# A change to a kernel

A Trainium2 kernel in raw Bass. Each change is traced through the code before it is run; then its result is given, and at the end why.

## The inputs

From the reference program:

~~~python
kernel_name = 'mk_xattn_ffn_d1_seqx_r2_6bf6b0'
~~~

The reference program's inputs, by name, type and shape:

~~~text
x: float32 [32, 512, 512]
ctx_1024: float32 [32, 512, 512]
L0_ffn_W_exp: float32 [512, 2048]
L0_ffn_b_exp: float32 [2048]
L0_ffn_up_weights: float32 [11, 1024, 2, 2]
L0_ffn_up_bias: float32 [2048]
L0_ffn_down_weights: float32 [11, 1024, 2, 2]
L0_ffn_W_con: float32 [2048, 512]
L0_ffn_b_con: float32 [512]
L0_ffn_down_bias: float32 [512]
~~~

## The kernel

This version passes the check below. Parts that the changes do not touch are left out, as marked.

~~~python
import concourse.bass as bass
from concourse import mybir
from contextlib import ExitStack
def xattn_ffn_program(nc, x_in, ctx_in, w_exp, b_exp, up_w, up_bias, down_w, w_con, b_con, down_bias, out):
    f32 = mybir.dt.float32
    f32r = mybir.dt.float32r
    i32 = mybir.dt.int32
    ALU = mybir.AluOpType
    ACT = mybir.ActivationFunctionType
    P = 128
    B, S, D = x_in.shape
    H = w_exp.shape[1]
    KD = D // P
    KH = H // P
    LOW = 7
    HIGH = up_w.shape[0] - LOW
# ... lines 17 to 31 left out
    NX = 16
# ... lines 33 to 50 left out
    with es:
        def sb(name, shape, dt=f32, stack=es):
            return stack.enter_context(nc.sbuf_tensor(name, shape, dt))
        def sem(name):
            return es.enter_context(nc.semaphore(name))
# ... lines 56 to 58 left out
        wcon = sb("wcon", [P, KH, D], stack=fold)
# ... lines 60 to 63 left out
        sel = sb("sel", [P, HIGH + 2, 2, P], stack=fold)
# ... lines 65 to 69 left out
        csrc_b = sb("csrc_b", [P, 32 * P], f32r, stack=over)
# ... lines 71 to 74 left out
        top_sel = sb("top_sel", [P, 4, 2, P], f32r, stack=over)
# ... lines 76 to 100 left out
        ident = sb("ident", [P, P])
# ... lines 102 to 116 left out
        hc_up = scr[:, 0:HIGH * PAIRS * 4].rearrange("p (s m e) -> p s m e", s=HIGH, m=PAIRS)
        same_e = scr[:, 128:128 + E]
        bias_rows = scr[0:2 * KH, 256:256 + P]
        bcol = scr[:, 384:384 + 2 * KH]
# ... lines 121 to 138 left out
        ps = [es.enter_context(nc.psum_tensor(f"ps{i}", [P, 512], f32)) for i in range(8)]
        ps_a, ps_b, ps_c, ps_yb = ps[0:4]
        ps_ya = ps[4:8]
        end_bank = (ps_yb, ps_a, ps_c, ps_b)
        ps_f = ps[5:8]
# ... lines 144 to 146 left out
        bias_loaded = sem("bias_loaded")
        wexp_loaded = [sem(f"wexp_loaded{c}") for c in range(4)]
        wcon_loaded = [sem("wcon_low_loaded"), sem("wcon_high_loaded")]
# ... lines 150 to 164 left out
        coef_lo = sem("coef_lo")
        coef_spread = sem("coef_spread")
        path_product = sem("path_product")
        low_matrix_ready = sem("low_matrix_ready")
        high_matrix_ready = sem("high_matrix_ready")
        bcol_turned = sem("bcol_turned")
        bcol_kept = sem("bcol_kept")
# ... lines 172 to 184 left out
        top_spread = sem("top_spread")
# ... lines 186 to 246 left out
        FOLD += [("turn_low", q, "act") for q in range(KH // 4)]
        FOLD += [("back", k, "act") for k in range(KH)]
        FOLD += [("low_dn", k, "split" if k % 2 else "act") for k in range(KH)]
        kept_count, kept_so_far = [], {"act": 0, "dve": 0}
        for _, _, who in FOLD:
            who = "dve" if who == "split" else who
            kept_so_far[who] += 1
            kept_count.append((who, kept_so_far[who]))
        def wait_kept(eng, kind, i):
            who, count = kept_count[fold_at(kind, i)]
            eng.wait_ge(fold_kept[who], count)
        def fold_at(kind, i):
            return [(a, b) for a, b, _ in FOLD].index((kind, i))
        def src_place(stage):
            n = 4 * KH << stage
            return (P // 2) >> stage, n - 4 * KH, n
        LOW_PLACE = [(0, 448), (0, 384), (0, 256), (0, 0), (1, 0), (2, 0)]
        HIGH_PLACE = [(4, 448), (4, 384), (4, 256), (4, 0)]
        LOWS = LOW - 1
        WHOLE = range(2)
        PARTED = range(LOWS - 2, LOWS)
        PARTS = len(PARTED) + 1
        PLAIN = range(len(WHOLE), PARTED[0])
        def low_part(dn, stage, lane):
            rows, off, n = src_place(stage)
            return low_parts[dn][lane:lane + rows, off:off + n].rearrange("q (b x) -> q b x", b=2)
        def low_whole(dn, stage):
            rows, off, n = src_place(stage)
            return low_src[dn][0:rows, off:off + n].rearrange("q (x b) -> q b x", b=2)
        def parts_zero(dn):
            first, last = src_place(PARTED[0])[1], sum(src_place(PARTED[-1])[1:])
# ... lines 278 to 283 stand in the diff
            lanes, outer = coef.shape[0], coef.shape[1]
            return eng.tensor_tensor(out=cur.rearrange("p (o a l) -> p o a l", o=outer, a=2),
                                     in0=prev.rearrange("p (o l) -> p o l", o=outer).unsqueeze(2)
                                     .to_broadcast([lanes, outer, 2, 1 << stage]), in1=coef, op=ALU.mult)
        def top_part(dn, lane):
# ... lines 289 to 295 stand in the diff
        def kept(kind, i, bank):
            whole = bank[:, :]
            if kind == "WT":
                return WT[:, i, :], whole
            if kind == "low_up":
                return low_folded[:, i, :], whole
            if kind == "high_up":
                return w1_columns(W1f, i), whole.rearrange("p (c k e) -> p c k e", c=KD, e=E)
            if kind == "turn_high":
                return HX[:, 1, 4 * i:4 * i + 4, :].rearrange("p a b -> p (a b)"), whole
            if kind == "high_dn":
                return Zd[:, :, i:H:R], whole.rearrange("p (c m) -> p c m", c=KD)
            if kind == "turn_low":
                return LX[:, 1, 4 * i:4 * i + 4, :].rearrange("p a b -> p (a b)"), whole
            assert kind == "back"
            return wcon[:, i, :], whole
        def w2_slot(i):
            slot = W2_USE[i][0]
            if slot in W2_W1F:
                return w2s[:, W2_W1F[slot]:W2_W1F[slot] + 2, :]
            pos, part = W2_XOP[slot]
            return xop[:, pos, part, :, :]
        def w2_space_free(eng, i):
            slot, use = W2_USE[i]
            if use:
                eng.wait_ge(w2_stored[slot], use * NX)
            elif slot in W2_W1F:
                eng.wait_ge(w1_lo, NG * (W2_W1F[slot] % NP + 1))
            elif W2_XOP[slot][0] == 6:
                eng.wait_ge(w1_stored[0][0], NP // 2 * NX)
                eng.wait_ge(w1_stored[0][1], NP // 2 * NX)
# ... lines 327 to 351 left out
        def load_coefs(eng, weights, dn):
            eng.dma_start(low_rows[dn], weights[0:len(WHOLE)].rearrange("s (k n) a b -> k s (n a b)", k=KH))\
               .then_inc(low_loaded[dn], NX)
            for stage in range(len(WHOLE), LOWS):
# ... lines 356 to 359 left out
        LOW_LOADS = 1 + LOWS - len(WHOLE)
# ... lines 361 to 363 left out
        def load_high(eng, weights, dn):
            for b in range(HIGH):
                rows, off, n = src_place(b)
                top = KH >> (b + 1)
                src = weights[LOW + b].rearrange("(i l e n) x y -> i e l (n x y)", i=top, e=E, n=R)
                dst = high_src[dn][0:rows, off:off + n].rearrange("q (l n) -> q l n", l=1 << b)
                for i in range(top):
# ... lines 371 to 375 left out
                eng.dma_start(out_rows[g, end * 2 + 1][:, j, :], xs[end % 2][Q * g:Q * g + Q, J + j, :])\
                  .then_inc(out_stored, NX)
        turned_out = kv[:, :, :].rearrange("p j d -> p (j d)").rearrange("p (c q n) -> p c q n", q=G, n=P)
        def move_xT(eng, h, q, moved):
            for g in range(G):
                eng.dma_start(raw[Q * q:Q * q + Q, h, :, g * P:(g + 1) * P],
                              turned_out[Q * g:Q * g + Q, :, q, :]).then_inc(moved, NX)
        @block.sync
        def _(sp):
            def load_tokens(dst, h, rows, t, loaded):
                for g in range(G):
                    sp.dma_start(dst[Q * g:Q * g + Q, J * h:J * h + J, :], rows[g, t]).then_inc(loaded, NX)
            wexp_src = w_exp.rearrange("(c p) h -> p c h", p=P)
            def load_wexp(q):
                part = slice(q * H // 4, (q + 1) * H // 4)
                sp.dma_start(wexp[:, :, part], wexp_src[:, :, part]).then_inc(wexp_loaded[q], NX)
            for q in range(4):
                load_wexp(q)
            load_tokens(kv, 0, ctx_rows, 0, ctx_loaded[0])
            load_high(sp, up_w, 0)
            load_tokens(xs[0], 0, x_rows, 0, x_loaded[0])
            load_tokens(xs[0], 1, x_rows, 1, x_loaded[1])
            for k in range(KH):
                who, count = kept_count[fold_at("low_up", k)]
                sp.wait_ge(fold_kept[who], count)
                sp.dma_start(up_dram[k], low_folded[:, k, :]).then_inc(up_stored, NX)
            load_top(sp, down_w, 1)
            up_src = up_dram.rearrange("k (e r) d -> (k e) (r d)", e=E)
            sp.wait_ge(up_stored, KH * NX)
            for q in range(4):
                cols = slice(q * R * D // 4, (q + 1) * R * D // 4)
# ... lines 407 to 413 stand in the diff
            def load_w1(n, slot):
                sp.dma_start(w1r[:, slot, :, :].rearrange("p a n -> p (a n)").bitcast(f32), w1_dram[n])\
                  .then_inc(w1_loaded[slot], NX)
            def load_w2(p, first=False):
                if first:
                    for k in (p, p + NP):
                        slot, use = W2_USE[k]
                        sp.wait_ge(w2_stored[slot], (use + 1) * NX)
                sp.dma_start(w2r[:, p % 2, :, :, :].rearrange("p k a d -> p (k a d)").bitcast(f32),
                             w2_dram[p].rearrange("p k a d -> p (k a d)")).then_inc(w2_loaded[p % 2], NX)
            def store_w1(n):
                p = W1_ORDER[n]
                for g, (m0, m1) in enumerate(GROUPS):
                    sp.wait_ge(w1_lo, NG * n + g + 1)
                    sp.dma_start(w1_dram[p * NM + m0:p * NM + m1].rearrange("m p n -> p m n"),
                                 w1_stage(n, g).rearrange("p m a n -> p m (a n)").bitcast(f32))\
                      .then_inc(w1_store_of(n, g)[0], NX)
            def store_w2(k):
                who, count = kept_count[fold_at("low_dn", k)]
                sp.wait_ge(fold_kept[who], count)
                sp.dma_start(w2_dram[k % NP, :, k // NP].rearrange("p a d -> p (a d)"),
                             w2_slot(k).rearrange("p a d -> p (a d)").bitcast(f32)).then_inc(w2_stored[W2_USE[k][0]], NX)
            sp.wait_ge(xn_turned, J)
            move_xT(sp, 0, 0, xT_moved[0])
            move_xT(sp, 0, 1, xT_moved[0])
            store_w1(0)
            store_w1(1)
            store_w1(2)
            store_w1(3)
            store_w1(4)
            store_w1(5)
# ... lines 445 to 477 left out
            def body(u, par, first, last):
                go = not last
                for p in range(NP):
# ... lines 481 to 507 left out
                    elif not (last and p >= NP - 1):
# ... lines 509 to 517 left out
        def _(pool):
            nc.gpsimd.memset(ident[:, :], 0.0).then_inc(ident_zero, 1)
            pool.wait_ge(ident_zero, 1)
            nc.gpsimd.affine_select(out=ident[:, :], in_=ident[:, :], compare_op=ALU.not_equal, fill=1.0, base=0,
                                    pattern=[[-1, P]], channel_multiplier=1).then_inc(ident_ready, 1)
            pool.wait_ge(sel_zero, 1)
            def choose(a, stage):
                rows = (P // 2) >> stage
                for bit in range(2):
                    v = a[0:rows, bit, :].rearrange("q (a b) -> q a b", b=1 << stage)
                    nc.gpsimd.affine_select(out=v, in_=v, compare_op=ALU.not_equal, fill=1.0, base=bit,
                                            pattern=[[-1, P >> stage], [0, 1 << stage]], channel_multiplier=2)\
                        .then_inc(sel_ready, 1)
            def choose_high(b):
                top = KH >> (b + 1)
                for bit in range(2):
                    v = sel[0:E * top, b, bit, :].rearrange("q (i t l e) -> q i t l e", t=2, l=1 << b, e=E)[:, :, bit]
                    nc.gpsimd.affine_select(out=v, in_=v, compare_op=ALU.not_equal, fill=1.0, base=0,
                                            pattern=[[-E, top], [0, 1 << b], [-1, E]], channel_multiplier=1)\
                        .then_inc(sel_ready, 1)
            nc.gpsimd.memset(sel_parts[:, :, :, :].bitcast(f32), 0.0).then_inc(sel_padded, 1)
            nc.gpsimd.memset(top_sel[:, :, :, :].bitcast(f32), 0.0).then_inc(sel_padded, 1)
            pool.wait_ge(sel_zero, 2)
            for stage in reversed(PARTED):
                choose(part_choice[:, stage - PARTED[0]], stage)
            v = top_choice[0:Q].rearrange("q o b (h m) -> q o b h m", h=2)
            for bit in range(2):
                nc.gpsimd.affine_select(out=v[:, :, bit, bit, :], in_=v[:, :, bit, bit, :], compare_op=ALU.not_equal,
                                        fill=1.0, base=0, pattern=[[-1, 4], [0, P // 2]], channel_multiplier=1)\
                    .then_inc(top_sel_ready, 1)
            for stage in reversed(PLAIN):
                choose(sel[:, HIGH + stage - PLAIN[0]], stage)
# ... lines 550 to 552 left out
            for b in range(HIGH):
# ... lines 554 to 556 left out
            pool.wait_ge(bias_loaded, 4 * NX)
# ... lines 558 to 561 left out
            def high_matrix(dn):
                pool.wait_ge(path_product, ALL_DONE if dn else UP_DONE)
                pool.wait_ge(mask_ready, 1)
                if dn:
                    pool.wait_ge(coef_spread, ALL_DONE)
# ... lines 567 to 635 left out
            for bit in range(HIGH):
                v = yb.rearrange("p (h s l) -> p h s l", s=2, l=1 << bit)
                c = hc_up[:, bit, :, :].rearrange("p (h l) e -> p h l e", l=1 << bit)
                tt = ybt.rearrange("p e (h l) -> p e h l", l=1 << bit)
# ... lines 640 to 647 left out
            nc.gpsimd.tensor_tensor(out=gelu_bias[:, :], in0=yb, in1=bcol[:, KH:2 * KH], op=ALU.add)\
# ... lines 649 to 662 left out
            for g in range(G):
                pool.dma_start(out_rows[g, end * 2], xs[end % 2][Q * g:Q * g + Q, 0:J, :]).then_inc(last_stored, NX)
        @block.scalar
        def _(act):
            load_coefs(act, up_w, 0)
            load_top(act, up_w, 0)
            act.dma_start(bias_rows[0:KH, :], b_exp.rearrange("(k p) -> k p", p=P)).then_inc(bias_loaded, NX)
            act.dma_start(bias_rows[KH:2 * KH, :], up_bias.rearrange("(k p) -> k p", p=P)).then_inc(bias_loaded, NX)
            def fold_step(kind, i):
                n = fold_at(kind, i)
                bank = ps_f[n % 3]
                if kind == "low_dn":
                    act.wait_ge(fold_made, n + 1)
                    w2_space_free(act, i)
                    act.activation(w2_slot(i)[:, 0, :], bank[:, :], ACT.Copy).then_inc(hi_split, 1)
                    if i % 2:
                        act.wait_ge(hi_taken, i // 2 + 1)
                        act.activation(w2_slot(i - 1)[:, 1, :], ps_f[(n - 1) % 3][:, :], ACT.Copy)\
                           .then_inc(fold_kept["act"], 1)
                elif FOLD[n][2] == "act":
                    act.wait_ge(fold_made, n + 1)
                    act.activation(*kept(kind, i, bank), ACT.Copy).then_inc(fold_kept["act"], 1)
            def square(u, h):
                act.wait_ge(ctx_loaded[h], (u + 1) * (G * NX))
                act.activation(ctx_rows_of(h), ctx_rows_of(h), ACT.Square).then_inc(squared, 1)
            def coefs_hi(dn, stage):
                act.wait_ge(low_loaded[dn], LOW_LOADS * NX)
                act.wait_ge(parts_zeroed[dn], 1)
                act.activation(low_part(dn, stage, 0), low_whole(dn, stage), ACT.Copy).then_inc(coef_hi, 1)
            def weights_hi(n, groups=range(NG)):
                if n == 0:
# ... lines 694 to 700 stand in the diff
                    stored, count = w1_store_of(n, g)
                    wait(act, stored, count * NX)
                    act.activation(w1_stage(n, g)[:, :, 0, :], w1_group(n, g), ACT.Copy).then_inc(w1_hi, 1)
            def tokens_hi(u, m, first):
                if not first:
                    act.wait_ge(m_done, u * PER + (m + 1 - NM))
                if first and m == 0:
                    act.wait_ge(first_moved[0], FIRST_MOVES * NX)
                if m in (0, 1):
                    act.wait_ge(xT_moved[0], moved_by(u))
                elif m == 5:
                    if first:
                        act.wait_ge(first_moved[1], FIRST_MOVES * NX)
                    act.wait_ge(xT_moved[1], moved_by(u))
                else:
                    act.wait_ge(xsum_ready, u * 4 + {3: 1, 4: 2, 2: 3, 6: 4}[m])
                act.activation(xop[:, XPOS[m], 0, :, :], x_source(m), ACT.Copy).then_inc(xhi_ready, 1)
            def top_hi(dn):
                act.wait_ge(top_loaded[dn], NX)
                act.wait_ge(top_zeroed, dn + 1)
                act.activation(top_part(dn, 0), top_whole(dn), ACT.Copy).then_inc(coef_hi, 1)
            act.wait_ge(ident_ready, 1)
            act.activation(scr[:, 1016:1024], ident[:, 0:8], ACT.Gelu)
            for k in range(KH):
                if k == KH // 2:
                    for stage in PARTED:
                        coefs_hi(0, stage)
                    top_hi(0)
                    act.dma_start(bias_row[:, :], b_con.partition_broadcast(P)).then_inc(bias_loaded, NX)
# ... lines 730 to 752 stand in the diff
            weights_hi(0, (2,))
            for r in range(3):
                fold_step("high_dn", r)
            act.activation(yb, ps[4][:, 256:256 + KH], ACT.Copy).then_inc(yb_kept, 1)
            weights_hi(1)
            for r in range(3, 8):
                fold_step("high_dn", r)
            weights_hi(2)
            for r in range(8, 12):
                fold_step("high_dn", r)
            weights_hi(3)
            for r in range(12, R):
                fold_step("high_dn", r)
            weights_hi(4)
            for q in range(KH // 4):
                fold_step("turn_low", q)
            for k in range(4):
                fold_step("back", k)
            weights_hi(5)
            for k in range(4, 10):
                fold_step("back", k)
            weights_hi(6)
            for k in range(10, KH):
                fold_step("back", k)
            tokens_hi(0, 0, True)
            for k in range(2):
                fold_step("low_dn", k)
            tokens_hi(0, 1, True)
            for k in range(2, 6):
                fold_step("low_dn", k)
# ... lines 783 to 798 left out
            def body(u, par, first, last):
                def copy(p, i, bank, m):
                    act.wait_ge(m_done, u * PER + (p * NM + m + 1))
                    act.activation(st[:, i, :], bank[:, :], ACT.Copy).then_inc(copied, 1)
# ... lines 803 to 812 left out
                def round_g(p, q, n):
# ... lines 814 to 816 left out
                    act.activation(ghi[:, p % 2, q, :], g32[:, q, :], ACT.Copy).then_inc(ghi_ready, 1)
                for p in range(NP):
# ... lines 819 to 821 left out
                    if p == 1 and first:
                        square(u + 1, 0)
# ... lines 824 to 845 left out
                    if p == 0 and not first and not last:
                        square(u + 1, 0)
                    if p == 1 and not last:
                        square(u + 1, 1)
# ... lines 850 to 860 left out
                        round_g(p, 3, 4)
                    if ahead:
                        tokens_hi(u + 1, 5, False)
            supers(act, body)
            for j in range(J):
                store_last_row(act, j, (2, 3))
        @block.vector
        def _(dve):
            nc.vector.memset(HX[0:Q, 0, 0:12, :], 0.0).then_inc(sel_zero, 1)
            nc.vector.memset(sel[:, :, :, :], 0.0).then_inc(sel_zero, 1)
            nc.vector.memset(decay[:, :], DECAY).then_inc(const_base, 1)
            nc.vector.memset(keep[:, :], -1).then_inc(const_base, 1)
            nc.vector.memset(carry[:, :], 0.0).then_inc(carry_saved, 1)
            nc.vector.memset(parts_zero(0), 0.0).then_inc(parts_zeroed[0], 1)
            nc.vector.memset(top_parts[0].bitcast(f32), 0.0).then_inc(top_zeroed, 1)
            dve.wait_ge(const_base, 2)
            nc.vector.memset(decay[:, :].rearrange("p (b i) -> p b i", i=Q)[:, :, 0:1], 0.0).then_inc(const_ready, 1)
            nc.vector.memset(keep[:, STEPS_PER_BATCH - 1:T:STEPS_PER_BATCH], 0).then_inc(const_ready, 1)
            dve.wait_ge(ident_ready, 1)
            nc.vector.reduce_sum(same_e, ident[:, :].rearrange("p (k e) -> p e k", e=E), axis=mybir.AxisListType.X)\
                .then_inc(mask_ready, 1)
            def spread_view(a, first, stage, outer):
                order = "p (o a l) -> p o a l"
                if not first and stage in WHOLE:
                    order = "p (l a o) -> p o a l"
                if not first and stage >= PARTED[0]:
                    order = "p (o l a) -> p o a l"
                return a.rearrange(order, o=outer, a=2, l=1 << stage)
            def path_products(dn, first, stages, places, full, spare, outer):
                prev = None
                for stage in range(stages):
# ... lines 892 to 898 stand in the diff
                    else:
                        dve.wait_ge(path_product, spreads(dn, first + stage - 1))
                        banks = max(1, n // 512)
                        m = n // banks
                        for c in range(banks):
                            coef = spread_view(ps[bank + c][:, col:col + m], first, stage, outer // banks)
                            last = path_stage(nc.vector, cur[:, c * m:(c + 1) * m],
                                              prev[:, c * m // 2:(c + 1) * m // 2], coef, stage)
                    last.then_inc(path_product, 1)
                    prev = cur
            def lane_rows(dn):
                dve.wait_ge(low_loaded[dn], LOW_LOADS * NX)
                for stage in WHOLE:
                    n = 1 << stage
                    src = low_rows[dn][:, stage, :].rearrange("k (q n b) -> k n q b", n=2 * n, b=2)
                    to = low_lanes[dn][:, 2 * n - 2:4 * n - 2, :].rearrange("k n (q b m) -> k n q b m", b=2, m=n)
                    for m in range(n):
                        nc.vector.tensor_copy(to[:, :, :, :, m], src).then_inc(lanes_ready, 1)
            def coefs_lo(dn, stages=PARTED):
                for stage in stages:
                    i = stage - PARTED[0]
                    dve.wait_ge(coef_hi, dn * PARTS + i + 1)
                    nc.vector.tensor_tensor(out=low_part(dn, stage, Q), in0=low_whole(dn, stage),
                                            in1=low_part(dn, stage, 0).bitcast(f32), op=ALU.subtract)\
                        .then_inc(coef_lo, 1)
            def top_lo(dn):
                dve.wait_ge(coef_hi, dn * PARTS + PARTS)
                nc.vector.tensor_tensor(out=top_part(dn, Q), in0=top_whole(dn), in1=top_part(dn, 0).bitcast(f32),
                                        op=ALU.subtract).then_inc(coef_lo, 1)
            def low_products(dn):
                if dn:
                    dve.wait_ge(low_matrix_ready, 1)
# ... lines 931 to 938 stand in the diff
            def high_products(dn):
                if dn:
                    dve.wait_ge(high_matrix_ready, 1)
                path_products(dn, LOWS, HIGH, HIGH_PLACE, high_full, high_half, R)
            def fold_step(kind, i):
                n = fold_at(kind, i)
                bank = ps_f[n % 3]
                if kind == "low_dn":
                    if i % 2 == 0:
                        return
                    dve.wait_ge(hi_split, i + 1)
                    nc.vector.tensor_tensor(out=w2_slot(i)[:, 1, :], in0=bank[:, :], in1=w2_slot(i)[:, 0, :].bitcast(f32),
                                            op=ALU.subtract).then_inc(fold_kept["dve"], 1)
                elif FOLD[n][2] == "dve":
                    dve.wait_ge(fold_made, n + 1)
                    nc.vector.tensor_copy(*kept(kind, i, bank)).then_inc(fold_kept["dve"], 1)
            def weights_lo(n):
                for g, (m0, m1) in enumerate(GROUPS):
                    dve.wait_ge(w1_hi, NG * n + g + 1)
                    nc.vector.tensor_tensor(out=w1_stage(n, g)[:, :, 1, :], in0=w1_group(n, g),
                                            in1=w1_stage(n, g)[:, :, 0, :].bitcast(f32), op=ALU.subtract).then_inc(w1_lo, 1)
            turned = kv[:, :, :].rearrange("p j d -> p (j d)").rearrange("p (b j i) -> p b j i", j=J, i=Q)
            def scan_chunk(t, h, j):
                n = t * J + j
                rows = ctx_rows_of(h)[:, j, :]
                if j == 0:
                    dve.wait_ge(squared, t + 1)
                if j:
                    dve.wait_ge(gate_turned, n)
                else:
                    wait(dve, xn_turned, t * J)
# ... lines 970 to 1033 left out
                    dve.wait_ge(x1_ready, t * J + J)
                dve.wait_ge(xn_ready, n + 1)
                nc.vector.transpose(turned[:, :, j, :], xn).then_inc(xn_turned, 1)
            def tokens_lo(u, m):
                dve.wait_ge(xhi_ready, u * NM + (XPOS[m] + 1))
                nc.vector.tensor_tensor(out=xop[:, XPOS[m], 1, :, :], in0=x_source(m),
                                        in1=xop[:, XPOS[m], 0, :, :].bitcast(f32), op=ALU.subtract).then_inc(xlo_ready, 1)
            def token_sum(u, i, first=False):
                r11, r12 = raw[:, 0, 0:2, :], raw[:, 1, 0:2, :]
                r21, r22 = raw[:, 0, 2:4, :], raw[:, 1, 2:4, :]
                if i == 0:
                    if first:
                        dve.wait_ge(first_moved[1], FIRST_MOVES * NX)
                    dve.wait_ge(xT_moved[1], moved_by(u))
                    dve.wait_ge(xlo_ready, u * NM + 1)
                if i in (1, 2, 3):
                    dve.wait_ge(xsum_ready, u * 4 + i)
                if i == 2:
                    dve.wait_ge(xlo_ready, u * NM + (XPOS[3] + 1))
                out, a, b = ((r11, r12, r11), (r12, r22, r12), (r11, r22, r11), (r21, r21, r11))[i]
                nc.vector.tensor_tensor(out=out, in0=a, in1=b, op=ALU.subtract).then_inc(xsum_ready, 1)
            for k in range(KH // 4):
                fold_step("WT", k)
            dve.wait_ge(sel_padded, 2)
            dve.wait_ge(sel_ready, 2 * len(PARTED))
            nc.vector.tensor_copy(sel_parts[0:Q], part_choice[0:Q]).then_inc(sel_rounded, 1)
            lane_rows(0)
            nc.vector.tensor_copy(sel_parts[Q:2 * Q], part_choice[0:Q]).then_inc(sel_rounded, 1)
            coefs_lo(0)
            dve.wait_ge(top_sel_ready, 2)
            for lane in (0, Q):
# ... lines 1065 to 1080 stand in the diff
                gate(0, 0, xs[0], j)
            means1(1)
            top_lo(1)
            low_products(1)
            high_products(1)
            for j in range(J):
                normalise(0, 0, xs[0], j)
            top_products(1)
            scan_chunk(1, 1, 0)
            scan_chunk(1, 1, 1)
            scan_chunk(1, 1, 2)
            weights_lo(0)
            weights_lo(1)
            scan_chunk(1, 1, 3)
            gate(1, 1, xs[0], 0)
            weights_lo(2)
            gate(1, 1, xs[0], 1)
            gate(1, 1, xs[0], 2)
            weights_lo(3)
            gate(1, 1, xs[0], 3)
            weights_lo(4)
            normalise(0, 1, xs[0], 0, first=True)
            normalise(0, 1, xs[0], 1, first=True)
            weights_lo(5)
            normalise(0, 1, xs[0], 2, first=True)
            normalise(0, 1, xs[0], 3, first=True)
            weights_lo(6)
            tokens_lo(0, 0)
            for k in range(2):
                fold_step("low_dn", k)
            tokens_lo(0, 1)
# ... lines 1112 to 1143 left out
            def body(u, par, first, last):
                x, nxt = xs[par], xs[1 - par]
                def take_b(p, j):
                    if p >= 0:
                        add_b(u, p, x, j)
                    elif not first:
                        add_b(u - 1, p + NP, nxt, j)
                def block_sum(p, n, bank, i, m):
# ... lines 1152 to 1156 left out
                    nc.vector.tensor_tensor(out=by_chunk(g32[:, q, :]), in0=by_token(bank[:, :]),
# ... lines 1158 to 1270 left out
            for j in range(J):
                finish_end(j)
            for j in range(J):
                add_b_end(j)
        @block.tensor
        def _(pe):
            pe.wait_ge(ident_ready, 1)
            def spread(dn):
                def stage_spread(src, place, stage, choice, order):
                    rows, off, n = src_place(stage)
                    bank, col = place
                    v = src[0:rows, off:off + n].rearrange(order, o=KH, a=2, b=2)
                    for bit in range(2):
                        last = nc.tensor.matmul(ps[bank][:, col:col + n // 2], sel[0:rows, choice, bit, :],
                                                v[:, :, :, :, bit], start=(bit == 0), stop=(bit == 1))
                    last.then_inc(coef_spread, 1)
                def whole_spread(place, stage):
                    bank, col = place
                    n = 2 << stage
                    for i in range(n):
                        at = col + i * KH
                        last = nc.tensor.matmul(ps[bank][:, at:at + KH], low_lanes[dn][:, n - 2 + i, :], ident[0:KH, 0:KH],
                                                start=True, stop=True)
                    last.then_inc(coef_spread, 1)
                def parted_spread(place, stage):
                    rows, off, n = src_place(stage)
                    bank = place[0]
                    for c in range(n // 1024):
                        for bit in range(2):
                            at = off + bit * (n // 2) + c * 512
                            last = nc.tensor.matmul(ps[bank + c][:, :], sel_parts[:, stage - PARTED[0], bit, :],
# ... lines 1302 to 1317 stand in the diff
                        if dn:
                            pe.wait_ge(path_product, max(stage, 3) + 1)
                        if stage in WHOLE:
                            pe.wait_ge(lanes_ready, 3 * dn + 2 * stage + 1)
                            whole_spread(LOW_PLACE[stage], stage)
                        elif stage in PARTED:
                            i = stage - PARTED[0]
                            pe.wait_ge(sel_rounded, 2)
                            pe.wait_ge(coef_lo, dn * PARTS + i + 1)
                            parted_spread(LOW_PLACE[stage], stage)
                        else:
                            pe.wait_ge(sel_ready, 2 * (LOWS - stage))
                            stage_spread(low_src[dn], LOW_PLACE[stage], stage, HIGH + stage - PLAIN[0], "q (o l a b) -> q o a l b")
                def high(stages):
                    pe.wait_ge(high_loaded[dn], HIGH_LOADS * NX)
                    pe.wait_ge(sel_ready, 2 * (len(PARTED) + len(PLAIN) + HIGH))
                    if dn:
                        pe.wait_ge(path_product, UP_DONE)
                    for b in stages:
                        stage_spread(high_src[dn], HIGH_PLACE[b], b, b, "q (l o a b) -> q o a l b")
                return low, high, top
            def fold_step(kind, i):
                n = fold_at(kind, i)
                bank = ps_f[n % 3]
                if n >= 3:
                    who, count = kept_count[n - 3]
                    pe.wait_ge(fold_kept[who], count)
                if kind == "low_up":
                    nc.tensor.matmul(bank[:, :], LX[:, 0, i, :], WT[:, i, :], start=True, stop=True)\
                        .then_inc(fold_made, 1)
                    return
                if kind == "low_dn":
                    wait_kept(pe, "back", i)
                    nc.tensor.matmul(bank[:, :], LX[:, 1, i, :], wcon[:, i, :], start=True, stop=True)\
                        .then_inc(fold_made, 1)
                    if i % 2:
                        pe.wait_ge(neg_ident_ready, 1)
                        pe.wait_ge(hi_split, i)
                        nc.tensor.matmul(ps_f[(n - 1) % 3][:, :], neg_ident[:, :], w2_slot(i - 1)[:, 0, :],
                                         start=False, stop=True, skip_group_check=True).then_inc(hi_taken, 1)
                    return
                for c in range(4):
                    o = bank[:, c * P:(c + 1) * P]
                    block_c = slice(c * P, (c + 1) * P)
                    if kind == "WT":
                        last = nc.tensor.transpose(o, wexp[:, c, i * P:(i + 1) * P], ident[:, :])
                    elif kind == "high_up":
                        last = nc.tensor.matmul(o, Z[:, i, block_c], HX[:, 0, i, :], start=True, stop=True)
                    elif kind == "turn_high":
                        last = nc.tensor.transpose(o, HX[:, 1, 4 * i + c, :], ident[:, :])
                    elif kind == "high_dn":
                        last = nc.tensor.matmul(o, wcon[:, i, block_c], HX[:, 1, i, :], start=True, stop=True)
                    elif kind == "turn_low":
                        last = nc.tensor.transpose(o, LX[:, 1, 4 * i + c, :], ident[:, :])
                    elif kind == "back":
                        last = nc.tensor.transpose(o, Zd[:, c, i * P:(i + 1) * P], ident[:, :])
                last.then_inc(fold_made, 1)
            spread_low, spread_high, spread_top = spread(0)
            spread_low_dn, spread_high_dn, spread_top_dn = spread(1)
            for k in range(KH):
                if k == KH // 2:
                    spread_low(range(LOWS))
# ... lines 1380 to 1406 stand in the diff
            last.then_inc(bias_low, 1)
            pe.wait_ge(high_matrix_ready, 2)
            for q in range(R // 4):
                fold_step("turn_high", q)
            for r in range(R):
                if r % (R // 2) == 0:
                    pe.wait_ge(wcon_loaded[r // (R // 2)], NX)
                wait_kept(pe, "turn_high", r // 4)
                fold_step("high_dn", r)
            pe.wait_ge(low_matrix_ready, 2)
            for q in range(KH // 4):
                fold_step("turn_low", q)
            pe.wait_ge(yb_kept, 1)
            wait_kept(pe, "high_dn", R - 2)
            wait_kept(pe, "high_dn", R - 1)
            for k in range(KH):
                fold_step("back", k)
            wait_kept(pe, "turn_low", KH // 4 - 1)
            for k in range(KH):
                fold_step("low_dn", k)
            wait_kept(pe, "low_dn", KH - 2)
            wait_kept(pe, "low_dn", KH - 1)
            def product(u, p, m, first):
                n = p * NM + m
                slot = n % RING
                if p == 0:
                    pe.wait_ge(xlo_ready, u * NM + (XPOS[m] + 1))
                if first and n < NM:
                    pe.wait_ge(w1_lo, NG * (NP - 1) + [m0 <= m < m1 for m0, m1 in GROUPS].index(True) + 1)
                else:
                    pe.wait_ge(w1_loaded[slot], u * (PER // RING * NX) + (n // RING + (slot == RING - 1)) * NX)
# ... lines 1438 to 1449 left out
                bank = (ps_b, ps_a, ps_b, ps_c, ps_b, ps_c, ps_b)[m]
                opens = m in (0, 1, 3)
                terms = [(w, v, c) for c in range(2) for w, v in ((0, 0), (0, 1), (1, 0))]
                for i, (w, v, c) in enumerate(terms):
                    last = nc.tensor.matmul(bank[:, :], w1r[:, slot, w, c * P:(c + 1) * P], xop[:, XPOS[m], v, c, :],
# ... lines 1455 to 1457 left out
            def down_a(u, p, part, first):
# ... lines 1459 to 1467 left out
                for j in js:
                    for i, (g, w) in enumerate(terms_of):
# ... lines 1470 to 1473 left out
            def down_b(u, p, j, first):
# ... lines 1475 to 1478 left out
                for kk in range(2):
                    q = (2, 1)[kk]
                    for i, (g, w) in enumerate(terms_of):
# ... lines 1482 to 1484 left out
            def body(u, par, first, last):
                def before(p, part, j):
                    if p:
                        if part is not None:
# ... lines 1489 to 1491 left out
                    elif not first:
                        if part is not None:
# ... lines 1494 to 1517 left out
            for j in range(J):
# ... lines 1519 to 1524 left out
                for kk in range(2):
                    q = (2, 1)[kk]
                    for i, (g, w) in enumerate(terms_of):
# ... lines 1528 to 1548 left out
~~~

## The check

Each version is built for the chip and then run in the instruction-level simulator with its race detector on. The run must end, and the outputs must be finite and agree with the reference within bounds. A version can fail by a data race, a semaphore race, a deadlock, NaN or inf, wrong values, a read of memory that it has not written, or a refusal by the build. The simulator fills memory that was never written with NaN and refuses most reads of bytes that still belong to an earlier tile. The race detector takes semaphore waits and drains, with what follows from them, as order. Queue order serves between TensorE's matmuls and transposes, except in the row-tile case below; on another engine it does not order a compute instruction's write after an earlier compute instruction's read, whatever the distance. It also counts as data races, when nothing orders them, two engines on one PSUM bank and 32-partition quadrant, reads included; two matmuls from different row tiles of one tiling mode into one bank and quadrant; and two Pool instructions in which different Q7 cores both read or both write the same 16 partitions, the cores being counted from each operand's start partition. A wait on an engine's compute instruction covers its earlier compute instructions. Most reads of SBUF or PSUM bytes last written under another tensor's name are refused, padding included.

## Change 1, to the kernel above

~~~diff
--- before.py
+++ after.py
@@ -278,6 +278,9 @@
             return low_parts[dn][:, first:last].bitcast(f32)
         def spreads(dn, stage):
             return dn * (LOWS + HIGH) + stage + 1
+        SPREAD_ORDER = (list(range(LOWS + HIGH)), [*range(PARTED[0]), *range(LOWS, LOWS + HIGH), *PARTED])
+        def spread_count(dn, stage):
+            return dn * (LOWS + HIGH) + SPREAD_ORDER[dn].index(stage) + 1
         UP_DONE = LOWS + HIGH
         ALL_DONE = 2 * UP_DONE
         def path_stage(eng, cur, prev, coef, stage):
@@ -289,7 +292,9 @@
             return top_parts[dn][lane:lane + 4].rearrange("q (b x) -> q b x", b=2)
         def top_whole(dn):
             return top_src[dn][0:4].rearrange("q (x b) -> q b x", b=2)
-        TOP_PLACE = (0, 1, 2, 3)
+        TOP_PLACE = ((4, 0, 1, 2), (0, 1, 2, 3))
+        TOPS = len(TOP_PLACE[0])
+        TOP_FREED = (None, PARTED[0] - 1, PARTED[0], LOWS - 1)
         def w1_columns(w, r):
             return w[:, :, :, r:P:R].rearrange("p k c e -> p c k e")
         Zd = Z[:, :, :].rearrange("p a b -> p (a b)").rearrange("p (c h) -> p c h", c=KD)
@@ -407,7 +412,8 @@
                 sp.dma_start(flat(Z[:, :, :])[:, cols], up_src[:, cols]).then_inc(z_loaded[q], NX)
             load_tokens(raw[:, 1, :, :], 0, ctx_rows, 1, ctx_loaded[1])
             wcon_src = w_con.rearrange("(k e r) d -> (k e) (r d)", e=E, r=R)
-            sp.wait_ge(coef_spread, spreads(1, LOWS - 1))
+            sp.wait_ge(coef_spread, spread_count(1, PARTED[0] - 1))
+            sp.wait_ge(coef_lo, PARTS + len(PARTED))
             for part in range(2):
                 cols = slice(part * R * D // 2, (part + 1) * R * D // 2)
                 sp.dma_start(flat(wcon[:, :, :])[:, cols], wcon_src[:, cols]).then_inc(wcon_loaded[part], NX)
@@ -694,7 +700,7 @@
                     act.wait_ge(bias_low, 1)
                     wait_kept(act, "high_up", R - 1)
                 if n == 1:
-                    act.wait_ge(top_spread, 2)
+                    act.wait_ge(top_spread, 2 * TOPS)
                 for g in groups:
                     if g == 2:
                         act.wait_ge(wsum_ready, 4 * n + 4)
@@ -730,23 +736,22 @@
                     act.dma_start(bias_tmp, down_bias.partition_broadcast(P)).then_inc(bias_loaded, NX)
                     for stage in PARTED:
                         coefs_hi(1, stage)
-                if k == 3 * KH // 4:
-                    square(0, 0)
                 fold_step("WT", k)
             for k in range(KH):
                 fold_step("low_up", k)
+                if k == 1:
+                    square(0, 0)
             top_hi(1)
             act.dma_start(hc_up, up_w[LOW:LOW + HIGH].rearrange("s (m p) a b -> p s m (a b)", p=P))\
                .then_inc(coef_loaded, NX)
             for r in range(R):
                 fold_step("high_up", r)
-                if r == 3:
+                if r == 9:
                     square(0, 1)
                     act.wait_ge(coef_spread, ALL_DONE)
                     act.activation(neg_ident[:, :], ident[:, :], ACT.Copy, scale=-1.0).then_inc(neg_ident_ready, 1)
-                if r == 12:
-                    act.wait_ge(bcol_turned, 1)
-                    act.activation(bcol, ps[4][:, 256:256 + 2 * KH], ACT.Copy).then_inc(bcol_kept, 1)
+            act.wait_ge(bcol_turned, 1)
+            act.activation(bcol, ps[4][:, 256:256 + 2 * KH], ACT.Copy).then_inc(bcol_kept, 1)
             weights_hi(0, (0, 1))
             for q in range(R // 4):
                 fold_step("turn_high", q)
@@ -892,7 +897,7 @@
                     n = outer << (stage + 1)
                     cur = (full if (stages - 1 - stage) % 2 == 0 else spare)[:, 0:n]
                     bank, col = places[stage]
-                    dve.wait_ge(coef_spread, spreads(dn, first + max(stage, 3)))
+                    dve.wait_ge(coef_spread, spread_count(dn, first + max(stage, PARTED[0] - 1)))
                     if prev is None:
                         last = nc.vector.tensor_copy(cur.rearrange("p (o a l) -> p o a l", o=outer, a=2),
                                                      spread_view(ps[bank][:, col:col + n], first, stage, outer))
@@ -931,8 +936,8 @@
                 path_products(dn, 0, LOWS, LOW_PLACE, half[:, :], flat(LX[:, dn, :, :]), KH)
             def top_products(dn):
                 dve.wait_ge(path_product, spreads(dn, LOWS - 1))
-                dve.wait_ge(top_spread, dn + 1)
-                for c, bank in enumerate(TOP_PLACE):
+                for c, bank in enumerate(TOP_PLACE[dn]):
+                    dve.wait_ge(top_spread, dn * TOPS + c + 1)
                     last = path_stage(nc.vector, flat(LX[:, dn, 4 * c:4 * c + 4, :]), half[:, 2 * c * P:2 * (c + 1) * P],
                                       spread_view(ps[bank][:, :], 0, LOW - 1, KH // 4), LOW - 1)
                 last.then_inc(low_matrix_ready, 1)
@@ -1065,16 +1070,15 @@
                 nc.vector.tensor_copy(top_sel[lane:lane + Q], top_choice[0:Q]).then_inc(top_sel_ready, 1)
             top_lo(0)
             low_products(0)
+            top_products(0)
             lane_rows(1)
-            coefs_lo(1, PARTED[0:1])
-            top_products(0)
-            coefs_lo(1, PARTED[1:2])
+            coefs_lo(1)
             dve.wait_ge(const_ready, 2)
             dve.wait_ge(bias_row_ready, 1)
             for j in range(J):
                 scan_chunk(0, 0, j)
+            high_products(0)
             stats1(0, 0, xs[0], range(J))
-            high_products(0)
             dve.wait_ge(mean1_ready, J)
             stats1(0, 1, xs[0], range(J), means=False)
             for j in range(J):
@@ -1302,16 +1306,19 @@
                                                     low_parts[dn][:, at:at + 512],
                                                     start=(bit == 0), stop=(bit == 1))
                     last.then_inc(coef_spread, 1)
-                def top():
+                def top(cs):
                     pe.wait_ge(top_sel_ready, 4)
                     pe.wait_ge(coef_lo, dn * PARTS + PARTS)
-                    pe.wait_ge(path_product, spreads(dn, LOWS - 1))
-                    for c, bank in enumerate(TOP_PLACE):
+                    for c in cs:
+                        if dn:
+                            pe.wait_ge(path_product, spreads(dn, LOWS - 1))
+                        elif TOP_FREED[c] is not None:
+                            pe.wait_ge(path_product, spreads(dn, TOP_FREED[c]))
                         for bit in range(2):
-                            last = nc.tensor.matmul(ps[bank][:, :], top_sel[:, c, bit, :],
+                            last = nc.tensor.matmul(ps[TOP_PLACE[dn][c]][:, :], top_sel[:, c, bit, :],
                                                     top_parts[dn][:, bit * 512:(bit + 1) * 512],
                                                     start=(bit == 0), stop=(bit == 1))
-                    last.then_inc(top_spread, 1)
+                        last.then_inc(top_spread, 1)
                 def low(stages):
                     pe.wait_ge(low_loaded[dn], LOW_LOADS * NX)
                     for stage in stages:
@@ -1380,27 +1387,30 @@
                 if k % 4 == 0:
                     pe.wait_ge(wexp_loaded[k // 4], NX)
                 if k == 3 * KH // 4:
-                    spread_top()
+                    spread_top((0, 1))
+                if k == 3 * KH // 4 + 2:
+                    spread_top((2,))
                 fold_step("WT", k)
+            spread_top((3,))
             pe.wait_ge(low_matrix_ready, 1)
             for k in range(KH):
                 wait_kept(pe, "WT", k)
                 fold_step("low_up", k)
             spread_high(range(HIGH))
-            spread_low_dn(range(LOWS))
+            spread_low_dn(range(PARTED[0]))
             spread_high_dn(range(HIGH))
             pe.wait_ge(high_matrix_ready, 1)
             for r in range(R):
                 if r % 4 == 0:
                     pe.wait_ge(z_loaded[r // 4], NX)
                 fold_step("high_up", r)
-                if r == 9:
-                    spread_top_dn()
-                if r == 11:
-                    pe.wait_ge(path_product, ALL_DONE)
-                    pe.wait_ge(bias_loaded, 4 * NX)
-                    nc.tensor.transpose(ps[4][:, 256:256 + 2 * KH], bias_rows, ident[0:2 * KH, 0:2 * KH])\
-                        .then_inc(bcol_turned, 1)
+                if r == 3:
+                    spread_low_dn(PARTED)
+            spread_top_dn((0, 1, 2, 3))
+            pe.wait_ge(path_product, ALL_DONE)
+            pe.wait_ge(bias_loaded, 4 * NX)
+            nc.tensor.transpose(ps[4][:, 256:256 + 2 * KH], bias_rows, ident[0:2 * KH, 0:2 * KH])\
+                .then_inc(bcol_turned, 1)
             pe.wait_ge(bcol_kept, 1)
             for k in range(KH):
                 last = nc.tensor.matmul(ps[4][:, 256 + k:257 + k], LX[:, 0, k, :], bcol[:, k:k + 1], start=True, stop=True)
~~~

### Trace

1. Hunks in order.
- `SPREAD_ORDER`/`spread_count`: the increment number of `coef_spread` for each stage.
- `TOP_PLACE`: one tuple per direction, dn 0 on banks 4,0,1,2 and dn 1 on 0..3; `TOPS`=4; `TOP_FREED`.
- SP: the `wcon` load waits `coef_spread` and `coef_lo`.
- `weights_hi(1)`: `top_spread` 8.
- ACT: `square(0,0)` goes to low_up k=1, `square(0,1)` and `neg_ident` to r=9, `bcol` behind the high_up loop.
- `path_products`: new count. `top_products`: one wait per bank.
- DVE: `top_products(0)` moves before `lane_rows(1)`; `high_products(0)` before `stats1(0, 0, ...)`.
- PE: `top(cs)` with an increment per bank; the dn 0 top split over the WT loop; dn 1 PARTED spreads moved to r=3; dn 1 top and the bias transpose behind the high_up loop.

2. Constants: LOWS=6, HIGH=4 (four entries of `HIGH_PLACE`), PARTED=4,5, PLAIN=2,3, PARTS=3, UP_DONE=10, ALL_DONE=20. The shapes fit KH=16: stage 4 has 512 columns (bank 1), stage 5 has 1024 (banks 2, 3). Stages 0..3 share bank 0 and the high stages bank 4. Fold banks are 5..7, disjoint from these.

3. Does `spread_count` match the PE's issue order? PE issues low dn0 (1..6), high dn0 (7..10), low dn1 stages 0..3 (11..14), high dn1 (15..18), PARTED at r=3 (19, 20). `SPREAD_ORDER[1]` is 0,1,2,3,6,7,8,9,4,5, giving stage 3 → 14, stage 6 → 15, stage 9 → 18, stage 4 → 19, stage 5 → 20. Equal throughout. The `max(stage, PARTED[0] - 1)` still means 3.

4. Does `path_product` keep the plain order? DVE runs low(0) 1..6, high(0) 7..10, low(1) 11..16, high(1) 17..20. `spreads` still numbers these correctly, so all waits on `path_product` hold their meaning.

5. Top spread, dn 0. c=0 into bank 4 waits on no product; no earlier printed use of bank 4 exists, since `spread_high` comes later. c=1 into bank 0 waits `spreads(0,3)`=4, when stages 0..3 have been read. c=2 into bank 1 waits 5, stage 4 read. c=3 into bank 2 waits 6, stage 5 read. While PE writes bank 1, DVE may read banks 2 and 3: different banks, so no collision by the Trainium skill's PSUM page.

6. DVE `top_products(0)` waits `top_spread` 1, 2, 3, 4 before banks 4, 0, 1, 2. Each `last.then_inc(top_spread, 1)` now stands inside the c loop, after both bits. Its target `LX[:,0]` was stage 4's spare, read by stage 5; `dve.wait_ge(path_product, spreads(dn, LOWS - 1))` closes that. The four results fill blocks 0..15 in steps of 4, and `low_matrix_ready` goes up on the last.

7. Reuse after dn 0: `spread_high` rewrites bank 4 and dn 1 low rewrites banks 0..3, where the latter's wait on `path_product` (`max(stage, 3) + 1`) covers only products. Could they overtake the reads of `top_products(0)`? PE passes `pe.wait_ge(low_matrix_ready, 1)` before low_up, hence before both. The wait closes this.

8. Is there a cycle in the WT loop? PE k=12 needs `coef_lo` 3 and `path_product` 4; those need ACT's `coefs_hi(0)`/`top_hi(0)` at its k=8 and PE's low spread at k=8. ACT reaches k=8 with WT 0..7 made. k=14 needs 5, the tail needs 6, and DVE reaches them without another PE event, all six dn 0 spreads being issued. Then `top_products(0)` follows immediately. `coefs_lo(1)` waits `coef_hi` 4 and 5, from ACT's WT loop, whose remaining steps PE supplies once products 4 and 5 are done. No cycle.

9. `squared`: DVE's `scan_chunk(0,0,0)` waits for 1, now from ACT after low_up k=1. Low_up needs `low_matrix_ready` 1, raised before the scan. `high_products(0)` comes after the scan as before, only ahead of `stats1`; it needs `coef_spread` 7..10 from PE, and PE's low_up needs ACT and DVE work ahead of the scan. PE's `spread_high_dn` then waits product 10. The moved block adds no dependency on statistics. Temporaries of `stats1` are left out.

10. High_up: PE waits `high_matrix_ready` 1 (Pool, after product 10). At r=3 it waits `path_product` 5 and 6 and `coef_lo` 4 and 5, all earlier DVE work. ACT at r=9 waits `coef_spread` 20, raised by PE at r=3. DVE `low_products(1)` stage 4 waits 19. After the loop PE needs `coef_lo` 6 (`top_lo(1)`, from `top_hi(1)` before ACT's high_up) and product 16. DVE requires only Pool, the loads and finished PE spreads up to there. Then product 20 opens the bias transpose.

11. `bcol`: ACT waits `bcol_turned` after its loop; PE's transpose follows its own loop, needing no later ACT act; PE then waits `bcol_kept` before the bias matmuls. `weights_hi(0, ...)` waits `bias_low` after that. The chain ends.

12. dn 1 top into banks 0..3 waits product 16 for every c, so every dn 1 low bank has been read. `top_products(1)` waits 5..8. `weights_hi(1)` waits 8, the same event as the old 2.

13. `wcon` on SP: 14 increments cover the whole and plain dn 1 spreads, hence reads of raw `low_src[1]` and lanes. `coef_lo` 3+2=5 covers DVE's reads of `low_whole(1, ...)`, and through `coef_hi` those of ACT. The parted matmuls, now possibly later, read `low_parts[1]`, an f32r buffer by its bitcasts. Could that lie under `wcon`? `csrc_b` is f32r in another stack and 4096 columns wide, which fits `low_parts` (last column 4032), but the placing lines are left out. Nothing printed puts it under `wcon`; the replaced wait fits raw sources there.

14. Other coefficient waits: Pool's high_matrix waits `ALL_DONE`, still complete at 20. `neg_ident` waits the same total. Any hidden waiter on a single `top_spread` is not visible.

15. Weighing: counts, banks and queues agree. The riskiest new access is the `wcon` load ahead of the PARTED spreads, held by `sp.wait_ge(coef_lo, PARTS + len(PARTED))`; next is the early top spread into banks 0..2, held by `spreads(dn, TOP_FREED[c])`. If a fault existed it would be a data race on a hidden overlay. The forecast is a pass.

Verdict before the run: it passes the check (chance of passing: 80 in 100).

### Result

The version failed with a data race.

~~~text
RaceCondition: Single-core race (core 0)
READ(csrc_b) without proper synchronization with prior op WRITE(wcon) that updates wcon_low_loaded to 16, but this READ only waited on wcon_low_loaded >= 0. The prior op is SDMA packets on HWDGE queue of SP (qSPDynamicHW) engines 0,1,2,3,4,5,6,7,8,9,10,11,12,13,14,15 (#56 on engine 0).
Prior Instruction I-127 :  SP DMACopy wait:S[coef_lo]>=5 out=[dt.float32@wcon_set:[[8192, 128], [1, 4096]]] in=[dt.float32@in_L0_ffn_W_con_dram_set:[[8192, 128], [1, 4096]]] queue=qSPDynamicHW mode=Copy oob_is_err=True cce_op=AluOpType.bypass single_packet=False ant_dge_precooked=True  update:S[wcon_low_loaded]+=16
Current Instruction I-16775 :  PE Matmult wait:S[coef_lo]>=4 out=[dt.float32@ps1_set:[[512, 128], [1, 512]]] in=[dt.float32r@csrc_b_set+960:[[4096, 128], [1, 512]], dt.float32r@sel_parts_set:[[512, 128], [1, 128]]] start_tensor_calc=True stop_tensor_calc=False tile_size=(128, 128) tile_position=(0, 0) 
~~~

## Trying a fix

The reader is PE's stage 4 parted matmul for dn 1: `csrc_b` offset 960 is `src_place(4)`'s offset, `ps1` is its bank, and `coef_lo` >= 4 is its own wait. The writer is the first half of SP's `wcon` load, whose `coef_lo` >= 5 shows only that the low parts were made. Its other wait, `spread_count(1, PARTED[0] - 1)`, is 14; the parted spreads, moved to r=3, raise 19 and 20. The changed SP waits therefore let the load overwrite their operand; step 13 raised this overlay and dismissed it. The load must follow stage 5's last matmul too, at offsets 1984 to 4031: count 20. SP is the place, since a PE wait would only make the spread read overwritten bytes. Count 20 makes the `coef_lo` wait redundant.

~~~diff
--- before.py
+++ after.py
@@ -413,6 +413,5 @@
             load_tokens(raw[:, 1, :, :], 0, ctx_rows, 1, ctx_loaded[1])
             wcon_src = w_con.rearrange("(k e r) d -> (k e) (r d)", e=E, r=R)
-            sp.wait_ge(coef_spread, spread_count(1, PARTED[0] - 1))
-            sp.wait_ge(coef_lo, PARTS + len(PARTED))
+            sp.wait_ge(coef_spread, spread_count(1, LOWS - 1))
             for part in range(2):
                 cols = slice(part * R * D // 2, (part + 1) * R * D // 2)
~~~

`spread_count(1, LOWS - 1)` is 20, raised after both parted spreads; PE waited for `coef_lo` 5 before it, so the copies and subtractions are covered as well. No cycle appears: the Z and context loads stand before this wait on SP, PE reaches r=3 without `wcon`, and `wcon` is first needed at high_dn. The remaining risk is a second overlay in left-out lines, met by the later reads of the top tensors or by the moved DVE steps. Chance of passing: 85 in 100.

The patched version passed the check.

The message shows that the first half of `wcon` overlays the stage 4 part in `csrc_b`, and the pass shows that count 20 closes the race without a deadlock. That stage 5's columns lie under `wcon` too rests on placing lines that are left out; the message names only stage 4. The patch cures the fault. It gives up the early start of the `wcon` load, which now cannot run beside the high dn 1 spreads or the first high_up steps. No printed place shows the same slip. The patched version was not run on a chip.

## Why change 1 failed

A load that reuses space has to be ordered after the completion of the last read there; a count that only releases the reader orders nothing after its read. Before the change, `spreads(1, LOWS - 1)` was 16, the end of all dn 1 low spreads in the old issue order. One count suffices because TensorE matmuls complete in program order, by the Trainium skill's TensorE page.

A chip would likely be harmed (not run): the spread can take `w_con` bytes for coefficients.

The trace in hindsight. Step 13 asked the right question, noted that `csrc_b` fits `low_parts`, then closed with "Nothing printed puts it under `wcon`; the replaced wait fits raw sources there." Step 15 called the `coef_lo` wait the line that holds the load.

The printed code did not rule the overlay out. `wcon` is entered on `stack=fold` and `csrc_b` on `stack=over`, separate stacks that allow an overlay; the lines that place them are left out, and the message settled it. The removed wait went through stage 5. It fits raw parted sources too, since PE waits for `coef_lo` 5 before stage 5's matmuls, but it also covered the matmul reads of `low_parts[1]`, which the new waits do not.

Step 10 had already shown `coef_lo` releasing those matmuls, so it cannot mark their end. Its claim that DVE requires "only Pool, the loads and finished PE spreads" leaves out ACT, on whose `squared` and `coef_hi` DVE also waits; no deadlock came of it.

To carry over. When a load that reuses space gets a new wait, or a read of that space is moved, list every reader there and check that each read's completion is ordered before the load, directly or through a chain of waits. A count raised by the producer that merely lets a reader start does not give that order.
